# A change to a kernel

A Trainium2 kernel in raw Bass. Each change is traced through the code before it is run; then its result is given, and at the end why.

## The inputs

From the reference program:

~~~python
kernel_name = 'mk_conv_seq_d2_conv_nchw128_r2_e094ff'
~~~

The reference program's inputs, by name, type and shape:

~~~text
x: float32 [32, 64, 56, 56]
L0_conv_w1: float32 [64, 64, 3, 3]
L0_conv_gamma1: float32 [64]
L0_conv_beta1: float32 [64]
L0_conv_w2: float32 [64, 64, 3, 3]
L0_conv_gamma2: float32 [64]
L0_conv_beta2: float32 [64]
L1_conv_a: float32 [64]
L1_conv_b: float32 [64]
L1_conv_alpha_table: float32 [32, 8]
L1_conv_mix: float32 [64, 8]
L1_conv_id_gain: float32 [64]
L1_conv_bias: float32 [64]
~~~

## The kernel

This version passes the check below. Parts that the changes do not touch are left out, as marked.

~~~python
from contextlib import ExitStack
import concourse.bass as bass
from concourse import mybir
F32 = mybir.dt.float32
F16 = mybir.dt.float16
BF16 = mybir.dt.bfloat16
I32 = mybir.dt.int32
U16 = mybir.dt.uint16
ALU = mybir.AluOpType
ACT = mybir.ActivationFunctionType
AX = mybir.AxisListType
N, C, H, W = 32, 64, 56, 56
P = 2 * C
PAIRS = N // 2
PX = H * W
HP, WP = H + 2, W + 2
TAPS = 9
ROWS = 8
TILE = ROWS * W
TILES = H // ROWS
EARLY_TILES = 3
EARLY = EARLY_TILES * ROWS + 1
BANK = 512
EPS = 1e-5
SPLIT = 64.0
K = 32
R = 8
CHUNK = PX // 2
CHUNKS = 2 * PAIRS
SUB = CHUNK // 4
QUADS = 4
TABLES = 5
STEPS = 16
CENTRES = STEPS + 1
T_ABS, T_CUBE, T_SQ, T_LIN, T_VAL = range(TABLES)
SIGN_QUADS = (1, 2, 3)
VECTOR_QUADS = (0,)
GROUP = 32
BUFS = 4
SHIFT = 192.0
POINT = 2.0 ** 25
TOP = 33 * POINT - 128
WIDEN = 256.0
# ... lines 44 to 46 left out
def wait_past(eng, sem, count):
    if not isinstance(count, int) or count > 0:
        eng.wait_ge(sem, count)
def in_front(eng, value):
    number = value if not hasattr(value, "offset") else value.offset * 4
    if not isinstance(number, int):
        eng.to_reg(number)
    return value
def convolutions(nc, sem, keep, wts, par_dram, mix_t, alpha_t, x, y1, y2):
    with ExitStack() as ctx:
        def sb(name, shape, dt=F32):
            return ctx.enter_context(nc.sbuf_tensor(name, shape, dt))
        xin = [sb(f"xin{b}", [P, PX]) for b in range(2)]
        split = [[sb(f"split{b}{i}", [P, HP * WP], F16) for i in range(2)] for b in range(2)]
        yout = [sb(f"yout{b}", [P, PX]) for b in range(2)]
        stats = sb("stats", [P, PAIRS * TILES, 6])
        mv = sb("mv", [P, 2])
        mean2 = sb("mean2", [P, 2])
        tmp = sb("tmp", [P, 8])
# ... lines 66 to 68 left out
        row_scale = sb("row_scale", [P, 2])
        mix_sb = sb("mix_sb", [R, P])
        mix_by_group = sb("mix_by_group", [R, 2, P])
        alpha_sb = sb("alpha_sb", [R, K])
        ident4 = sb("ident4", [P, GROUP])
        ctl = sb("ctl", [P, 3, K + 4])
# ... lines 75 to 83 left out
        dhi16 = sb("dhi16", [P, 2, TABLES, QUADS], F16)
        dhi = sb("dhi", [P, 2, TABLES, QUADS])
        dlo = sb("dlo", [P, 2, TABLES, QUADS])
        acc = ctx.enter_context(nc.psum_tensor("acc", [P, TILES, BANK], F32))
        ps_small = ctx.enter_context(nc.psum_tensor("ps_small", [P, BANK], F32))
        par, cst, avg, thr = keep["par"], keep["cst"], keep["avg"], keep["thr"]
        w_loaded = [sem(f"w_loaded{n}") for n in range(2)]
        small_loaded = sem("small_loaded")
        loaded = [sem(f"x_loaded{b}") for b in range(2)]
        stored = [sem(f"y_stored{b}") for b in range(2)]
        early_loaded = sem("early_x_loaded")
        early_normed = sem("early_normed")
        early_hi = sem("early_hi_done")
        early_lo = sem("early_lo_done")
        w_chain = sem("w_chain")
        w_ready = sem("first_weights_ready")
        second_weights_ready = sem("second_weights_ready")
        pool_chain = sem("pool_chain")
        averaging_ready = sem("averaging_ready")
        table_ready = sem("table_ready")
        steps_ready = sem("steps_ready")
        chain = sem("table_chain")
        borders_clear = sem("borders_clear")
        normed = sem("normed")
        hi_done = sem("hi_done")
        lo_done = sem("lo_done")
        tile_done = sem("tile_done")
        evacuated = sem("evacuated")
        counted = sem("counted")
        tail = sem("bn_chain")
        stats_ready = sem("stats_ready")
        mean_ready = sem("mean_ready")
# ... lines 116 to 120 left out
        half_rounds = PAIRS // 2
        x_first = x[0]
        def inner(t, first, end):
            return t[:, :].rearrange("p (h w) -> p h w", h=HP)[:, 1 + first:1 + end, 1:W + 1]
        def rows(t, first, end):
            return t[:, :].rearrange("p (h w) -> p h w", h=H)[:, first:end, :]
        def pieces(g, conv):
            if isinstance(g, int) and g == conv * PAIRS:
                return ((True, 0, EARLY), (False, EARLY, H))
            return ((False, 0, H),)
        def rounds(eng, conv, body):
            first, last = conv * half_rounds, (conv + 1) * half_rounds - 1
            body(first, first)
            with eng.Fori(first + 1, last) as i:
                body(i, None)
            body(last, last)
        def is_last(n):
            return n in (half_rounds - 1, 2 * half_rounds - 1)
        @block.sync
        def _(sp):
            sp.dma_start(xin[0][:, 0:EARLY * W], x[0][:, 0:EARLY * W]).then_inc(early_loaded, 16)
            for half in range(2):
                sp.dma_start(raw[0][half * C:(half + 1) * C, :], wts[0]).then_inc(w_loaded[0], 16)
            sp.dma_start(xin[0][:, EARLY * W:PX], x[0][:, EARLY * W:PX]).then_inc(loaded[0], 16)
            sp.dma_start(xin[1][:, :], x[1]).then_inc(loaded[1], 16)
            for half in range(2):
                sp.dma_start(raw[1][half * C:(half + 1) * C, :], wts[1]).then_inc(w_loaded[1], 16)
                sp.dma_start(par[half * C:(half + 1) * C, :], par_dram).then_inc(small_loaded, 16)
                sp.dma_start(mix_sb[:, half * C:(half + 1) * C], mix_t).then_inc(small_loaded, 16)
                for g in range(4):
                    sp.dma_start(mix_by_group[:, half, g * GROUP:(g + 1) * GROUP],
                                 mix_t[:, half * GROUP:(half + 1) * GROUP]).then_inc(small_loaded, 16)
            sp.dma_start(alpha_sb[:, :], alpha_t).then_inc(small_loaded, 16)
            def body(i, n, src, dst, base):
                if n == 2 * half_rounds - 1:
                    sp.wait_ge(stored[0], 16 * (half_rounds + 1))
                    for half in range(2):
                        px = slice(half * CHUNK, (half + 1) * CHUNK)
                        sp.dma_start(keep["zbuf"][half][:, :], y2[0][:, px]).then_inc(keep["y_loaded"][half], 16)
                        sp.dma_start(keep["lin"][half][:, :], x_first[:, px]).then_inc(keep["x_loaded"][half], 16)
                for b in range(2):
                    g = 2 * i + b
                    if not is_last(n):
                        following = in_front(sp, src[g + 2 - base])
                        sp.wait_ge(lo_done, 2 * g + 2)
                        sp.dma_start(xin[b][:, :], following).then_inc(loaded[b], 16)
                    place = in_front(sp, dst[g - base])
                    sp.wait_ge(evacuated, 2 * g + 2)
                    sp.dma_start(place, yout[b][:, :]).then_inc(stored[b], 16)
                    if n == half_rounds - 1:
                        sp.wait_ge(lo_done, 2 * g + 2)
                        sp.wait_ge(stored[b], 16)
                        sp.dma_start(xin[b][:, :], y1[b]).then_inc(loaded[b], 16)
            rounds(sp, 0, lambda i, n: body(i, n, x, y1, 0))
            for b in range(2):
                sp.wait_ge(stored[b], 16 * half_rounds)
            rounds(sp, 1, lambda i, n: body(i, n, y1, y2, PAIRS))
            for b in range(2):
                sp.wait_ge(stored[b], 32 * half_rounds)
        @block.gpsimd
        def _(pool):
            done = [0]
            def link(ins):
                done[0] += 1
                ins.then_inc(pool_chain, 1)
                pool.wait_ge(pool_chain, done[0])
            link(pool.memset(avg[:, :], 0.0))
            for base in (0, -C, C):
                link(pool.affine_select(out=avg[:, :], in_=avg[:, :], compare_op=ALU.not_equal, fill=0.5,
                                        base=base, pattern=[[-1, P]], channel_multiplier=1))
            pool.memset(tmp[:, 7:8], 0.0).then_inc(averaging_ready, 1)
            link(pool.memset(ident4[:, :], 0.0))
            for g in range(4):
                link(pool.affine_select(out=ident4[:, :], in_=ident4[:, :], compare_op=ALU.not_equal, fill=1.0,
                                        base=-g * GROUP, pattern=[[-1, GROUP]], channel_multiplier=1))
            link(pool.memset(cst[:, CELL_B:CELL_B + 1], SHIFT - 0.5 + 2.0 ** -10))
            for q in range(QUADS):
                for g in range(4):
                    above = SHIFT + 1 + 2 * (4 * q + g)
                    link(pool.memset(thr[g * GROUP:(g + 1) * GROUP, q:q + 1],
                                     0.5 - above if q in SIGN_QUADS else above))
            pool.wait_ge(w_loaded[1], 32)
            link(pool.tensor_scalar(below[1][:, :], raw[1][:, :], 0.0, None, ALU.is_lt))
            link(pool.tensor_scalar(signs[1][:, :], raw[1][:, :], 0.0, None, ALU.is_gt))
            link(pool.tensor_tensor(signs[1][:, :], signs[1][:, :], below[1][:, :], ALU.subtract))
            pool.wait_ge(w_ready, 2)
            for part in range(2):
                pool.tensor_scalar(keep["w"][1][part][:, :], signs[1][:, :], row_scale[:, part:part + 1],
                                   None, ALU.mult).then_inc(second_weights_ready, 1)
            pool.wait_ge(steps_ready, 1)
            for t in range(TABLES):
                for half in range(2):
                    for q in range(QUADS):
                        for part, d in enumerate((dhi, dlo)):
                            link(pool.tensor_scalar(keep["diag"][part][:, half, t, q, :], ident4[:, :],
                                                    d[:, half, t, q:q + 1], None, ALU.mult))
        @block.scalar
        def _(act):
            def hi_parts(g, b, i, conv):
                if not (isinstance(g, int) and g < 2):
                    act.wait_ge(tile_done, TILES * (g - 1))
                for early, first, end in pieces(g, conv):
                    if early and conv == 0:
                        act.wait_ge(early_loaded, 16)
                    else:
                        act.wait_ge(loaded[b], 16 * i + 16)
                    if conv == 1:
                        act.activation(rows(xin[b], first, end), rows(xin[b], first, end), ACT.Relu,
                                       bias=cst[:, BN1_B:BN1_B + 1],
                                       scale=cst[:, BN1_S:BN1_S + 1]).then_inc(early_normed if early else normed, 1)
                        if early:
                            act.wait_ge(early_normed, 1)
                        else:
                            act.wait_ge(normed, g + 1 - PAIRS)
                    for img in range(2):
                        half = slice(img * C, (img + 1) * C)
                        act.activation(inner(split[b][img], first, end)[half], rows(xin[b], first, end)[half],
                                       ACT.Identity, scale=1.0 / SPLIT).then_inc(early_hi if early else hi_done, 1)
            def evacuate(g, b, i):
                wait_past(act, stored[b], 16 * i)
                wait_past(act, counted, TILES * (g - 1))
                for part, (lo, hi) in enumerate(((0, 4), (4, TILES))):
                    act.wait_ge(tile_done, TILES * g + hi)
                    act.activation(yout[b][:, lo * TILE:hi * TILE].rearrange("p (t x) -> p t x", x=TILE),
                                   acc[:, lo:hi, 0:TILE], ACT.Copy).then_inc(evacuated, 1)
            def convolve(conv):
                start = conv * half_rounds
                hi_parts(2 * start, 0, start, conv)
                def body(i, n):
                    hi_parts(2 * i + 1, 1, i, conv)
                    evacuate(2 * i, 0, i)
                    if not is_last(n):
                        hi_parts(2 * i + 2, 0, i + 1, conv)
                    evacuate(2 * i + 1, 1, i)
                rounds(act, conv, body)
                act.wait_ge(var_ready, conv + 1)
                act.activation(tmp[:, 2:3], tmp[:, 1:2], ACT.Sqrt).then_inc(root_ready, 1)
                act.wait_ge(bn_ready, conv + 1)
                if conv == 1:
                    act.wait_ge(spline_ready, 1)
            act.wait_ge(w_chain, 4)
            act.activation(tmp[:, 5:6], row_scale[:, 0:1], ACT.Identity)
            convolve(0)
            convolve(1)
        @block.vector
        def _(dve):
            count = {w_chain: 0, chain: 0, tail: 0}
            def link(ins, of):
                count[of] += 1
                ins.then_inc(of, 1)
                dve.wait_ge(of, count[of])
            for part in range(2):
                link(dve.memset(row_scale[part * C:(part + 1) * C, part:part + 1], SPLIT), w_chain)
                link(dve.memset(row_scale[part * C:(part + 1) * C, 1 - part:2 - part], 1.0), w_chain)
            for t in (*split[0], *split[1]):
                image = t[:, :].rearrange("p (h w) -> p h w", h=HP)
                dve.memset(image[:, 0:HP:HP - 1, :], 0.0).then_inc(borders_clear, 1)
                dve.memset(image[:, 1:H + 1, 0:WP:WP - 1], 0.0).then_inc(borders_clear, 1)
            dve.wait_ge(w_loaded[0], 32)
            link(dve.tensor_scalar(below[0][:, :], raw[0][:, :], 0.0, None, ALU.is_lt), w_chain)
            link(dve.scalar_tensor_tensor(out=signs[0][:, :], in0=raw[0][:, :], scalar=0.0, in1=below[0][:, :],
                                          op0=ALU.is_gt, op1=ALU.subtract), w_chain)
            for part in range(2):
                dve.tensor_scalar(keep["w"][0][part][:, :], signs[0][:, :], row_scale[:, part:part + 1],
                                  None, ALU.mult).then_inc(w_ready, 1)
            def lo_parts(g, b, conv):
                for early, first, end in pieces(g, conv):
                    for img in range(2):
                        if early:
                            dve.wait_ge(early_hi, 2 * conv + img + 1)
                        else:
                            dve.wait_ge(hi_done, 2 * g + img + 1)
                        half = slice(img * C, (img + 1) * C)
                        other = slice((1 - img) * C, (2 - img) * C)
                        dve.scalar_tensor_tensor(out=inner(split[b][img], first, end)[other],
                                                 in0=inner(split[b][img], first, end)[half], scalar=-SPLIT,
                                                 in1=rows(xin[b], first, end)[half], op0=ALU.mult,
                                                 op1=ALU.add).then_inc(early_lo if early else lo_done, 1)
            def take_stats(g, b, base):
                for t in range(TILES):
                    dve.wait_ge(evacuated, 2 * g + 1 + (t >= 4))
                    dve.bn_stats(stats[:, bass.ds(TILES * (g - base) + t, 1), :],
                                 yout[b][:, t * TILE:(t + 1) * TILE]).then_inc(counted, 1)
            def tables():
                def col(c):
                    return cst[:, c:c + 1]
                def odd(first):
                    return ctl[:, :, first:first + 2 * CENTRES - 1:2]
                dve.wait_ge(table_ready, 1)
                link(dve.tensor_copy(ctl[:, :, 2:K + 2], ps_small[:, 0:3 * K].rearrange("p (l k) -> p l k", l=3)),
                     chain)
                for to, at in ((0, 2), (1, 2), (K + 2, K + 1), (K + 3, K + 1)):
                    link(dve.tensor_copy(ctl[:, :, to:to + 1], ctl[:, :, at:at + 1]), chain)
                link(dve.tensor_reduce(amax[:, :], ctl[:, :, :], AX.X, ALU.max, apply_absolute_value=True), chain)
# ... lines 315 to 345 left out
                link(dve.tensor_tensor(keep["first"][:, :], coef[:, 0, :, 0], halves[:, :], ALU.add), chain)
# ... lines 347 to 365 left out
            def spline_constants():
                def col(c):
                    return cst[:, c:c + 1]
# ... lines 369 to 376 left out
                first = keep["first"][:, T_VAL:T_VAL + 1]
                dve.tensor_tensor(first, first, t, ALU.add).then_inc(spline_ready, 1)
                dve.wait_ge(spline_ready, 1)
            def norm(conv, s, gamma):
                dve.wait_ge(counted, (conv + 1) * PAIRS * TILES)
                dve.bn_aggr(mv[:, :], stats[:, :, :]).then_inc(stats_ready, 1)
                dve.wait_ge(mean_ready, conv + 1)
                link(dve.tensor_copy(mean2[:, :], ps_small[:, 128:130]), tail)
                link(dve.tensor_tensor(tmp[:, 0:1], mv[:, 0:1], mean2[:, 0:1], ALU.subtract), tail)
                link(dve.tensor_tensor(tmp[:, 0:1], tmp[:, 0:1], tmp[:, 0:1], ALU.mult), tail)
                link(dve.tensor_scalar(tmp[:, 0:1], tmp[:, 0:1], EPS, None, ALU.add), tail)
                dve.tensor_tensor(tmp[:, 1:2], tmp[:, 0:1], mean2[:, 1:2], ALU.add).then_inc(var_ready, 1)
                dve.wait_ge(root_ready, conv + 1)
                root, r, t = tmp[:, 2:3], tmp[:, 3:4], tmp[:, 4:5]
# ... lines 391 to 399 left out
            for conv, (s, gamma) in enumerate(((BN1_S, GAMMA1), (BN2_S, GAMMA2))):
                base = conv * PAIRS
                lo_parts(base, 0, conv)
                def body(i, n):
                    lo_parts(2 * i + 1, 1, conv)
                    take_stats(2 * i, 0, base)
                    if not is_last(n):
                        lo_parts(2 * i + 2, 0, conv)
                    take_stats(2 * i + 1, 1, base)
                    if n == 0:
                        tables()
                rounds(dve, conv, body)
                norm(conv, s, gamma)
            spline_constants()
        @block.tensor
        def _(pe):
            def conv_pair(g, b, weights, conv):
                apart = len(pieces(g, conv)) > 1
                if apart:
                    pe.wait_ge(early_lo, 2 * conv + 2)
                else:
                    pe.wait_ge(lo_done, 2 * g + 2)
                for t in range(TILES):
                    if apart and t == EARLY_TILES:
                        pe.wait_ge(lo_done, 2 * g + 2)
                    wait_past(pe, evacuated, 2 * (g - 1) + 1 + (t >= 4))
                    for tap in range(TAPS):
                        dy, dx = divmod(tap, 3)
                        for img in range(2):
                            src_rows = split[b][img][:, :].rearrange("p (h w) -> p h w", h=HP)
                            mm = pe.matmul(acc[img * C:(img + 1) * C, t, 0:TILE],
                                           weights[img][:, tap * C:(tap + 1) * C],
                                           src_rows[:, t * ROWS + dy:t * ROWS + dy + ROWS, dx:dx + W],
                                           start=(tap == 0), stop=(tap == TAPS - 1))
                    mm.then_inc(tile_done, 1)
            pe.wait_ge(w_ready, 2)
            pe.wait_ge(borders_clear, 8)
            for conv in range(2):
                def body(i, n):
                    for b in range(2):
                        conv_pair(2 * i + b, b, keep["w"][conv], conv)
                    if n == 0:
                        pe.wait_ge(small_loaded, 13 * 16)
                        for l, mix in enumerate((mix_sb[:, :], mix_by_group[:, 0, :], mix_by_group[:, 1, :])):
                            mm = pe.matmul(ps_small[:, l * K:(l + 1) * K], mix, alpha_sb[:, :], start=True, stop=True)
                        mm.then_inc(table_ready, 1)
                rounds(pe, conv, body)
                pe.wait_ge(stats_ready, conv + 1)
                if conv == 0:
                    pe.wait_ge(averaging_ready, 1)
                    pe.wait_ge(second_weights_ready, 2)
                pe.matmul(ps_small[:, 128:130], avg[:, :], mv[:, :], start=True, stop=True).then_inc(mean_ready, 1)
def spline(nc, sem, keep, y2, x, out):
    with ExitStack() as ctx:
        def sb(name, shape, dt=F32):
            return ctx.enter_context(nc.sbuf_tensor(name, shape, dt))
        place, lin = keep["zbuf"], keep["lin"]
# ... lines 457 to 462 left out
        tab = [ctx.enter_context(nc.psum_tensor(f"tab{s}", [P, 4, BANK], F32)) for s in range(2)]
        cst, par, thr, first = keep["cst"], keep["par"], keep["thr"], keep["first"]
        y_loaded, x_loaded = keep["y_loaded"], keep["x_loaded"]
        copied = [sem(f"cell_copied{b}") for b in range(2)]
        stored = [sem(f"out_stored{b}") for b in range(BUFS)]
# ... lines 468 to 476 left out
        table_ready = sem("table_summed")
# ... lines 478 to 483 left out
        def cc(c):
            return cst[:, c:c + 1]
        def quarters(t):
            return t[:, :].rearrange("p (q x) -> p q x", q=4)
        def summed(i, b, t):
            return tab[(b + t) % 2][:, :, 0:SUB]
        def rounds(eng, body):
            def four(i, n):
                for b in range(BUFS):
                    body(i, b, n)
            last = CHUNKS // BUFS - 1
            four(0, 0)
            with eng.Fori(1, last) as i:
                four(i, None)
            four(last, last)
        def exists(n, b):
            return n is None or 0 <= BUFS * n + b < CHUNKS
        @block.sync
        def _(sp):
            def part(t, i, b):
                return in_front(sp, t[2 * i + b // 2][:, (b % 2) * CHUNK:(b % 2 + 1) * CHUNK])
            def load(i, b):
                c = BUFS * i + b
                ysrc = part(y2, i, b)
                xsrc = part(x, i, b)
                before, free = in_front(sp, c - 1), in_front(sp, 16 * (i + b // BUFS))
                wait_past(sp, offset_ready, before)
                wait_past(sp, cell_ready, before)
                sp.dma_start(place[b % 2][:, :], ysrc).then_inc(y_loaded[b % 2], 16)
                wait_past(sp, stored[b % BUFS], free)
                sp.dma_start(lin[b % BUFS][:, :], xsrc).then_inc(x_loaded[b % BUFS], 16)
            def spread(i, b):
                c = BUFS * i + b
                made, used = in_front(sp, c + 1), in_front(sp, len(VECTOR_QUADS) * (c - 1))
                used_signs = in_front(sp, len(SIGN_QUADS) * (c - 1))
                sp.wait_ge(cell_ready, made)
                wait_past(sp, mask_ready, used)
                wait_past(sp, sign_mask_ready, used_signs)
                for g in range(4):
                    for j in range(4):
                        sp.dma_start(cell4[b % 2][g * GROUP:(g + 1) * GROUP, j, :],
                                     cell[b % 2][j * GROUP:(j + 1) * GROUP, :]).then_inc(copied[b % 2], 16)
            def store(i, b):
                dst = part(out, i, b)
                made = in_front(sp, BUFS * i + b + 1)
                sp.wait_ge(whole, made)
                sp.dma_start(dst, lin[b % BUFS][:, :]).then_inc(stored[b % BUFS], 16)
            spread(0, 0)
            load(0, 2)
            spread(0, 1)
            def body(i, b, n):
                if exists(n, b - 1):
                    store(i, b - 1)
                if exists(n, b + 3):
                    load(i, b + 3)
                if exists(n, b + 2):
                    spread(i, b + 2)
            rounds(sp, body)
            store(CHUNKS // BUFS - 1, BUFS - 1)
            for b in range(BUFS):
                sp.wait_ge(stored[b], 16 * (CHUNKS // BUFS))
        @block.scalar
        def _(act):
            def position(i, b):
                act.wait_ge(sum_ready, BUFS * i + b + 1)
                act.activation(place[b % 2][:, :], lin[b % BUFS][:, :], ACT.Identity, bias=cc(U_B),
                               scale=cc(U_S)).then_inc(place_ready, 1)
            def cells(i, b):
                act.wait_ge(fixed_ready, BUFS * i + b + 1)
                wait_past(act, copied[b % 2], 256 * (2 * i + b // 2))
                upper = place[b % 2][:, :].bitcast(U16)[:, 1:2 * CHUNK:2]
                act.activation(cell[b % 2][:, :], upper, ACT.Identity, bias=cc(CELL_B),
                               scale=2.0 ** -9).then_inc(cell_ready, 1)
            def sides(i, b):
                c = BUFS * i + b
                act.wait_ge(offset_ready, c + 1)
                wait_past(act, cubes_ready, c)
                act.activation(side[:, :], offset[b % 2][:, :], ACT.Abs, scale=1 / POINT).then_inc(side_ready, 1)
            def sign_mask(i, b, q):
                act.wait_ge(copied[b % 2], 256 * (2 * i + b // 2 + 1))
                wait_past(act, table_ready, TABLES * (BUFS * i + b - 1))
                act.activation(mask[b % 2][q][:, :, :], cell4[b % 2][:, :, :], ACT.Sign,
                               bias=thr[:, q:q + 1]).then_inc(sign_mask_ready, 1)
            position(0, 0)
            position(0, 1)
            cells(0, 0)
            sign_mask(0, 0, SIGN_QUADS[0])
            sign_mask(0, 0, SIGN_QUADS[1])
            cells(0, 1)
            sign_mask(0, 0, SIGN_QUADS[2])
            sides(0, 0)
            def body(i, b, n):
                following, after = exists(n, b + 1), exists(n, b + 2)
                if following:
                    sign_mask(i, b + 1, SIGN_QUADS[0])
                if after:
                    position(i, b + 2)
                if following:
                    sign_mask(i, b + 1, SIGN_QUADS[1])
                if after:
                    cells(i, b + 2)
                if following:
                    sign_mask(i, b + 1, SIGN_QUADS[2])
                    sides(i, b + 1)
            rounds(act, body)
        @block.vector
        def _(dve):
            def total(i, b):
                dve.wait_ge(y_loaded[b % 2], 16 * (2 * i + b // 2 + 1))
                dve.wait_ge(x_loaded[b % BUFS], 16 * (i + b // BUFS + 1))
                dve.scalar_tensor_tensor(out=lin[b % BUFS][:, :], in0=place[b % 2][:, :], scalar=cc(BN2_S),
                                         in1=lin[b % BUFS][:, :], op0=ALU.mult, op1=ALU.add).then_inc(sum_ready, 1)
            def fixed(i, b):
                dve.wait_ge(place_ready, BUFS * i + b + 1)
                dve.tensor_scalar(place[b % 2][:, :].bitcast(I32), place[b % 2][:, :], cc(U_LO), cc(U_HI), ALU.max,
                                  ALU.min).then_inc(fixed_ready, 1)
# ... lines 600 to 610 left out
            def masks(i, b):
                dve.wait_ge(copied[b % 2], 256 * (2 * i + b // 2 + 1))
                wait_past(dve, table_ready, TABLES * (BUFS * i + b - 1))
                for q in VECTOR_QUADS:
                    dve.tensor_scalar(mask[b % 2][q][:, :, :], cell4[b % 2][:, :, :], thr[:, q:q + 1], None,
                                      ALU.is_ge).then_inc(mask_ready, 1)
            def base(t):
                return first[:, t:t + 1]
            def used(i, b, t):
                return TABLES * (BUFS * i + b) + t + 1
            def side_product(i, b):
                dve.wait_ge(side_ready, BUFS * i + b + 1)
                dve.wait_ge(table_ready, used(i, b, T_ABS))
                dve.scalar_tensor_tensor(out=quarters(side), in0=summed(i, b, T_ABS), scalar=base(T_ABS),
                                         in1=quarters(side), op0=ALU.add, op1=ALU.mult).then_inc(table_used, 1)
            def cube_product(i, b):
                dve.wait_ge(offset_ready, BUFS * i + b + 1)
                wait_past(dve, whole, BUFS * i + b)
                dve.wait_ge(table_ready, used(i, b, T_CUBE))
                dve.scalar_tensor_tensor(out=quarters(poly), in0=summed(i, b, T_CUBE), scalar=base(T_CUBE),
                                         in1=quarters(offset[b % 2]), op0=ALU.add, op1=ALU.mult).then_inc(table_used, 1)
            def both_cubes(i, b):
                dve.wait_ge(table_used, used(i, b, T_CUBE))
                dve.scalar_tensor_tensor(out=poly[:, :], in0=poly[:, :], scalar=1 / POINT, in1=side[:, :],
                                         op0=ALU.mult, op1=ALU.add).then_inc(cubes_ready, 1)
            def add_table(i, b, t, made):
                dve.wait_ge(made, BUFS * i + b + 1)
                dve.wait_ge(table_ready, used(i, b, t))
                dve.scalar_tensor_tensor(out=quarters(poly), in0=summed(i, b, t), scalar=base(t),
                                         in1=quarters(poly), op0=ALU.add, op1=ALU.add).then_inc(table_used, 1)
            def times_offset(i, b, t, done):
                dve.wait_ge(table_used, used(i, b, t))
                dve.scalar_tensor_tensor(out=poly[:, :], in0=offset[b % 2][:, :], scalar=1 / POINT, in1=poly[:, :],
                                         op0=ALU.mult, op1=ALU.mult).then_inc(done, 1)
# ... lines 645 to 657 left out
            def body(i, b, n):
                previous, following, after = exists(n, b - 1), exists(n, b + 1), exists(n, b + 2)
                if previous:
                    add_table(i, b - 1, T_VAL, slope_ready)
                if after:
                    total(i, b + 2)
                if previous:
                    finish(i, b - 1)
                side_product(i, b)
                if after:
                    fixed(i, b + 2)
                    linear(i, b + 2)
                if following:
                    offsets(i, b + 1)
                cube_product(i, b)
                if following:
                    masks(i, b + 1)
                both_cubes(i, b)
                add_table(i, b, T_SQ, cubes_ready)
                times_offset(i, b, T_SQ, square_ready)
                add_table(i, b, T_LIN, square_ready)
                times_offset(i, b, T_LIN, slope_ready)
# ... lines 680 to 684 left out
        def _(pe):
            def table(i, b, t):
                c = BUFS * i + b
                wait_past(pe, table_used, TABLES * c + t - 1)
                for q in range(QUADS):
                    if t == 0 and q in SIGN_QUADS:
                        pe.wait_ge(sign_mask_ready, len(SIGN_QUADS) * c + SIGN_QUADS.index(q) + 1)
                    elif t == 0:
                        pe.wait_ge(mask_ready, len(VECTOR_QUADS) * c + VECTOR_QUADS.index(q) + 1)
                    for sub in range(4):
                        for part in range(2):
                            for j in range(4):
                                mm = pe.matmul(tab[(b + t) % 2][j * GROUP:(j + 1) * GROUP, sub, 0:SUB],
                                               keep["diag"][part][:, j % 2, t, q, :],
                                               mask[b % 2][q][:, j, sub * SUB:(sub + 1) * SUB],
                                               start=(q == 0 and part == 0),
                                               stop=(q == QUADS - 1 and part == 1))
                mm.then_inc(table_ready, 1)
            def body(i, b, n):
                for t in range(TABLES):
                    table(i, b, t)
            rounds(pe, body)
def build(nc, x, w1, w2, par_dram, mix_t, alpha_t, out):
    y1 = nc.dram_tensor("y1_scratch", (PAIRS, P, PX), F32).ap()
    y2 = nc.dram_tensor("y2_scratch", (PAIRS, P, PX), F32).ap()
    x_pairs = x.rearrange("(j a) c h w -> j (a c) (h w)", a=2)
    out_pairs = out.rearrange("(j a) c h w -> j (a c) (h w)", a=2)
    with ExitStack() as ctx:
        def sb(name, shape, dt=F32):
            return ctx.enter_context(nc.sbuf_tensor(name, shape, dt))
        def sem(name):
            return ctx.enter_context(nc.semaphore(name))
# ... lines 717 to 719 left out
            "avg": sb("avg", [P, P]),
            "thr": sb("thr", [P, QUADS]),
            "first": sb("first", [P, TABLES]),
# ... lines 723 to 731 left out
def kernel(x, L0_conv_w1, L0_conv_gamma1, L0_conv_beta1, L0_conv_w2, L0_conv_gamma2, L0_conv_beta2,
# ... lines 733 to 746 left out
    args = [nc.dram_tensor("in_" + name, a.shape, F32, kind="ExternalInput").ap() for name, a in arrays.items()]
    out = nc.dram_tensor("out", (N, C, H, W), F32, kind="ExternalOutput").ap()
# ... lines 749 to 752 left out
~~~

## The check

Each version is built for the chip and then run in the instruction-level simulator with its race detector on. The run must end, and the outputs must be finite and agree with the reference within bounds. A version can fail by a data race, a semaphore race, a deadlock, NaN or inf, wrong values, a read of memory that it has not written, or a refusal by the build. The simulator fills memory that was never written with NaN and refuses most reads of bytes that still belong to an earlier tile. The race detector takes semaphore waits and drains, with what follows from them, as order. Queue order serves between TensorE's matmuls and transposes, except in the row-tile case below; on another engine it does not order a compute instruction's write after an earlier compute instruction's read, whatever the distance. It also counts as data races, when nothing orders them, two engines on one PSUM bank and 32-partition quadrant, reads included; two matmuls from different row tiles of one tiling mode into one bank and quadrant; and two Pool instructions in which different Q7 cores both read or both write the same 16 partitions, the cores being counted from each operand's start partition. A wait on an engine's compute instruction covers its earlier compute instructions. Most reads of SBUF or PSUM bytes last written under another tensor's name are refused, padding included.

## Change 1, to the kernel above

~~~diff
--- before.py
+++ after.py
@@ -15,11 +15,15 @@
 PX = H * W
 HP, WP = H + 2, W + 2
 TAPS = 9
-ROWS = 8
+ROWS = 7
 TILE = ROWS * W
-TILES = H // ROWS
-EARLY_TILES = 3
-EARLY = EARLY_TILES * ROWS + 1
+TILES = 4
+BANDS = 2
+BAND = H // BANDS
+EARLY_TILES = 2
+EARLY_ROWS = ((0, 15), (27, 43))
+LATE_ROWS = ((15, 27), (43, H))
+COUNTS = 2 * TILES
 BANK = 512
 EPS = 1e-5
 SPLIT = 64.0
@@ -57,9 +61,9 @@
         def sb(name, shape, dt=F32):
             return ctx.enter_context(nc.sbuf_tensor(name, shape, dt))
         xin = [sb(f"xin{b}", [P, PX]) for b in range(2)]
-        split = [[sb(f"split{b}{i}", [P, HP * WP], F16) for i in range(2)] for b in range(2)]
+        split = [[sb(f"split{b}{part}", [P, HP * WP], F16) for part in range(2)] for b in range(2)]
         yout = [sb(f"yout{b}", [P, PX]) for b in range(2)]
-        stats = sb("stats", [P, PAIRS * TILES, 6])
+        stats = sb("stats", [P, PAIRS * COUNTS, 6])
         mv = sb("mv", [P, 2])
         mean2 = sb("mean2", [P, 2])
         tmp = sb("tmp", [P, 8])
@@ -84,14 +88,15 @@
         dhi16 = sb("dhi16", [P, 2, TABLES, QUADS], F16)
         dhi = sb("dhi", [P, 2, TABLES, QUADS])
         dlo = sb("dlo", [P, 2, TABLES, QUADS])
-        acc = ctx.enter_context(nc.psum_tensor("acc", [P, TILES, BANK], F32))
-        ps_small = ctx.enter_context(nc.psum_tensor("ps_small", [P, BANK], F32))
+        acc = ctx.enter_context(nc.psum_tensor("acc", [P, 2 * TILES, BANK], F32))
+        ps_small = acc[:, 2 * TILES - 1, TILE:BANK]
         par, cst, avg, thr = keep["par"], keep["cst"], keep["avg"], keep["thr"]
         w_loaded = [sem(f"w_loaded{n}") for n in range(2)]
         small_loaded = sem("small_loaded")
         loaded = [sem(f"x_loaded{b}") for b in range(2)]
         stored = [sem(f"y_stored{b}") for b in range(2)]
         early_loaded = sem("early_x_loaded")
+        late_loaded = sem("late_x_loaded")
         early_normed = sem("early_normed")
         early_hi = sem("early_hi_done")
         early_lo = sem("early_lo_done")
@@ -101,6 +106,8 @@
         pool_chain = sem("pool_chain")
         averaging_ready = sem("averaging_ready")
         table_ready = sem("table_ready")
+        table_copied = sem("table_copied")
+        tile_begun = sem("tile_begun")
         steps_ready = sem("steps_ready")
         chain = sem("table_chain")
         borders_clear = sem("borders_clear")
@@ -126,8 +133,14 @@
             return t[:, :].rearrange("p (h w) -> p h w", h=H)[:, first:end, :]
         def pieces(g, conv):
             if isinstance(g, int) and g == conv * PAIRS:
-                return ((True, 0, EARLY), (False, EARLY, H))
-            return ((False, 0, H),)
+                return [(True, first, end) for first, end in EARLY_ROWS] + [(False, first, end) for first, end in LATE_ROWS]
+            return [(False, 0, H)]
+        def parts_of(g, conv):
+            return len(pieces(g, conv)) // 2 or 1
+        def late(g, conv):
+            return g + 1 + (conv + 1)
+        def by_band(t):
+            return t[:, :].rearrange("p (r x) -> p r x", r=2)
         def rounds(eng, conv, body):
             first, last = conv * half_rounds, (conv + 1) * half_rounds - 1
             body(first, first)
@@ -138,10 +151,12 @@
             return n in (half_rounds - 1, 2 * half_rounds - 1)
         @block.sync
         def _(sp):
-            sp.dma_start(xin[0][:, 0:EARLY * W], x[0][:, 0:EARLY * W]).then_inc(early_loaded, 16)
+            for first, end in EARLY_ROWS:
+                sp.dma_start(xin[0][:, first * W:end * W], x[0][:, first * W:end * W]).then_inc(early_loaded, 16)
             for half in range(2):
                 sp.dma_start(raw[0][half * C:(half + 1) * C, :], wts[0]).then_inc(w_loaded[0], 16)
-            sp.dma_start(xin[0][:, EARLY * W:PX], x[0][:, EARLY * W:PX]).then_inc(loaded[0], 16)
+            for first, end in LATE_ROWS:
+                sp.dma_start(xin[0][:, first * W:end * W], x[0][:, first * W:end * W]).then_inc(late_loaded, 16)
             sp.dma_start(xin[1][:, :], x[1]).then_inc(loaded[1], 16)
             for half in range(2):
                 sp.dma_start(raw[1][half * C:(half + 1) * C, :], wts[1]).then_inc(w_loaded[1], 16)
@@ -151,9 +166,10 @@
                     sp.dma_start(mix_by_group[:, half, g * GROUP:(g + 1) * GROUP],
                                  mix_t[:, half * GROUP:(half + 1) * GROUP]).then_inc(small_loaded, 16)
             sp.dma_start(alpha_sb[:, :], alpha_t).then_inc(small_loaded, 16)
-            def body(i, n, src, dst, base):
+            def body(i, n, src, dst, conv):
+                base = conv * PAIRS
                 if n == 2 * half_rounds - 1:
-                    sp.wait_ge(stored[0], 16 * (half_rounds + 1))
+                    sp.wait_ge(stored[0], 32 * (half_rounds + 1))
                     for half in range(2):
                         px = slice(half * CHUNK, (half + 1) * CHUNK)
                         sp.dma_start(keep["zbuf"][half][:, :], y2[0][:, px]).then_inc(keep["y_loaded"][half], 16)
@@ -162,21 +178,25 @@
                     g = 2 * i + b
                     if not is_last(n):
                         following = in_front(sp, src[g + 2 - base])
-                        sp.wait_ge(lo_done, 2 * g + 2)
+                        used = in_front(sp, late(g, conv))
+                        sp.wait_ge(lo_done, used)
                         sp.dma_start(xin[b][:, :], following).then_inc(loaded[b], 16)
-                    place = in_front(sp, dst[g - base])
-                    sp.wait_ge(evacuated, 2 * g + 2)
-                    sp.dma_start(place, yout[b][:, :]).then_inc(stored[b], 16)
+                    place = dst[g - base].rearrange("(a c) (h x) -> h c a x", a=2, h=BANDS)
+                    places = [in_front(sp, place[band]) for band in range(BANDS)]
+                    done = in_front(sp, 2 * g + 2)
+                    sp.wait_ge(evacuated, done)
+                    for band in range(BANDS):
+                        sp.dma_start(places[band], by_band(yout[b])[band * C:(band + 1) * C]).then_inc(stored[b], 16)
                     if n == half_rounds - 1:
-                        sp.wait_ge(lo_done, 2 * g + 2)
-                        sp.wait_ge(stored[b], 16)
+                        sp.wait_ge(lo_done, late(g, conv))
+                        sp.wait_ge(stored[b], 32)
                         sp.dma_start(xin[b][:, :], y1[b]).then_inc(loaded[b], 16)
             rounds(sp, 0, lambda i, n: body(i, n, x, y1, 0))
             for b in range(2):
-                sp.wait_ge(stored[b], 16 * half_rounds)
-            rounds(sp, 1, lambda i, n: body(i, n, y1, y2, PAIRS))
+                sp.wait_ge(stored[b], 32 * half_rounds)
+            rounds(sp, 1, lambda i, n: body(i, n, y1, y2, 1))
             for b in range(2):
-                sp.wait_ge(stored[b], 32 * half_rounds)
+                sp.wait_ge(stored[b], 64 * half_rounds)
         @block.gpsimd
         def _(pool):
             done = [0]
@@ -203,7 +223,6 @@
             link(pool.tensor_scalar(below[1][:, :], raw[1][:, :], 0.0, None, ALU.is_lt))
             link(pool.tensor_scalar(signs[1][:, :], raw[1][:, :], 0.0, None, ALU.is_gt))
             link(pool.tensor_tensor(signs[1][:, :], signs[1][:, :], below[1][:, :], ALU.subtract))
-            pool.wait_ge(w_ready, 2)
             for part in range(2):
                 pool.tensor_scalar(keep["w"][1][part][:, :], signs[1][:, :], row_scale[:, part:part + 1],
                                    None, ALU.mult).then_inc(second_weights_ready, 1)
@@ -221,28 +240,31 @@
                     act.wait_ge(tile_done, TILES * (g - 1))
                 for early, first, end in pieces(g, conv):
                     if early and conv == 0:
-                        act.wait_ge(early_loaded, 16)
+                        act.wait_ge(early_loaded, 32)
+                    elif isinstance(g, int) and g == 0:
+                        act.wait_ge(late_loaded, 32)
                     else:
-                        act.wait_ge(loaded[b], 16 * i + 16)
+                        act.wait_ge(loaded[b], 16 * i + 16 * b)
                     if conv == 1:
                         act.activation(rows(xin[b], first, end), rows(xin[b], first, end), ACT.Relu,
                                        bias=cst[:, BN1_B:BN1_B + 1],
                                        scale=cst[:, BN1_S:BN1_S + 1]).then_inc(early_normed if early else normed, 1)
                         if early:
-                            act.wait_ge(early_normed, 1)
+                            act.wait_ge(early_normed, 1 + EARLY_ROWS.index((first, end)))
+                        elif (first, end) in LATE_ROWS:
+                            act.wait_ge(normed, 1 + LATE_ROWS.index((first, end)))
                         else:
-                            act.wait_ge(normed, g + 1 - PAIRS)
-                    for img in range(2):
-                        half = slice(img * C, (img + 1) * C)
-                        act.activation(inner(split[b][img], first, end)[half], rows(xin[b], first, end)[half],
-                                       ACT.Identity, scale=1.0 / SPLIT).then_inc(early_hi if early else hi_done, 1)
+                            act.wait_ge(normed, g + 2 - PAIRS)
+                    act.activation(inner(split[b][0], first, end), rows(xin[b], first, end),
+                                   ACT.Identity, scale=1.0 / SPLIT).then_inc(early_hi if early else hi_done, 1)
             def evacuate(g, b, i):
-                wait_past(act, stored[b], 16 * i)
-                wait_past(act, counted, TILES * (g - 1))
-                for part, (lo, hi) in enumerate(((0, 4), (4, TILES))):
-                    act.wait_ge(tile_done, TILES * g + hi)
-                    act.activation(yout[b][:, lo * TILE:hi * TILE].rearrange("p (t x) -> p t x", x=TILE),
-                                   acc[:, lo:hi, 0:TILE], ACT.Copy).then_inc(evacuated, 1)
+                wait_past(act, stored[b], 32 * i)
+                wait_past(act, counted, COUNTS * (g - 1))
+                for part in range(2):
+                    act.wait_ge(tile_done, TILES * g + 2 * part + 2)
+                    act.activation(yout[b][:, :].rearrange("p (r k x) -> p k r x", r=2, k=TILES)[:, 2 * part:2 * part + 2],
+                                   acc[:, 4 * part:4 * part + 4, 0:TILE].rearrange("p (k r) x -> p k r x", r=2),
+                                   ACT.Copy).then_inc(evacuated, 1)
             def convolve(conv):
                 start = conv * half_rounds
                 hi_parts(2 * start, 0, start, conv)
@@ -258,7 +280,7 @@
                 act.wait_ge(bn_ready, conv + 1)
                 if conv == 1:
                     act.wait_ge(spline_ready, 1)
-            act.wait_ge(w_chain, 4)
+            act.wait_ge(w_chain, 1)
             act.activation(tmp[:, 5:6], row_scale[:, 0:1], ACT.Identity)
             convolve(0)
             convolve(1)
@@ -269,9 +291,8 @@
                 count[of] += 1
                 ins.then_inc(of, 1)
                 dve.wait_ge(of, count[of])
-            for part in range(2):
-                link(dve.memset(row_scale[part * C:(part + 1) * C, part:part + 1], SPLIT), w_chain)
-                link(dve.memset(row_scale[part * C:(part + 1) * C, 1 - part:2 - part], 1.0), w_chain)
+            for part, scale in enumerate((SPLIT, 1.0)):
+                link(dve.memset(row_scale[:, part:part + 1], scale), w_chain)
             for t in (*split[0], *split[1]):
                 image = t[:, :].rearrange("p (h w) -> p h w", h=HP)
                 dve.memset(image[:, 0:HP:HP - 1, :], 0.0).then_inc(borders_clear, 1)
@@ -285,30 +306,31 @@
                                   None, ALU.mult).then_inc(w_ready, 1)
             def lo_parts(g, b, conv):
                 for early, first, end in pieces(g, conv):
-                    for img in range(2):
-                        if early:
-                            dve.wait_ge(early_hi, 2 * conv + img + 1)
-                        else:
-                            dve.wait_ge(hi_done, 2 * g + img + 1)
-                        half = slice(img * C, (img + 1) * C)
-                        other = slice((1 - img) * C, (2 - img) * C)
-                        dve.scalar_tensor_tensor(out=inner(split[b][img], first, end)[other],
-                                                 in0=inner(split[b][img], first, end)[half], scalar=-SPLIT,
-                                                 in1=rows(xin[b], first, end)[half], op0=ALU.mult,
-                                                 op1=ALU.add).then_inc(early_lo if early else lo_done, 1)
+                    if early:
+                        dve.wait_ge(early_hi, 2 * conv + 1 + EARLY_ROWS.index((first, end)))
+                    elif (first, end) in LATE_ROWS:
+                        dve.wait_ge(hi_done, late(g, conv) - 1 + LATE_ROWS.index((first, end)))
+                    else:
+                        dve.wait_ge(hi_done, late(g, conv))
+                    dve.scalar_tensor_tensor(out=inner(split[b][1], first, end), in0=inner(split[b][0], first, end),
+                                             scalar=-SPLIT, in1=rows(xin[b], first, end), op0=ALU.mult,
+                                             op1=ALU.add).then_inc(early_lo if early else lo_done, 1)
             def take_stats(g, b, base):
-                for t in range(TILES):
-                    dve.wait_ge(evacuated, 2 * g + 1 + (t >= 4))
-                    dve.bn_stats(stats[:, bass.ds(TILES * (g - base) + t, 1), :],
-                                 yout[b][:, t * TILE:(t + 1) * TILE]).then_inc(counted, 1)
+                for t in range(COUNTS):
+                    part, r, k = t // 4, t // 2 % 2, t // 4 * 2 + t % 2
+                    dve.wait_ge(evacuated, 2 * g + 1 + part)
+                    own = slice((r * TILES + k) * TILE, (r * TILES + k + 1) * TILE)
+                    dve.bn_stats(stats[:, bass.ds(COUNTS * (g - base) + t, 1), :], yout[b][:, own]).then_inc(counted, 1)
+            def copy_table():
+                dve.wait_ge(table_ready, 1)
+                dve.tensor_copy(ctl[:, :, 2:K + 2],
+                                ps_small[:, 0:3 * K].rearrange("p (l k) -> p l k", l=3)).then_inc(table_copied, 1)
             def tables():
                 def col(c):
                     return cst[:, c:c + 1]
                 def odd(first):
                     return ctl[:, :, first:first + 2 * CENTRES - 1:2]
-                dve.wait_ge(table_ready, 1)
-                link(dve.tensor_copy(ctl[:, :, 2:K + 2], ps_small[:, 0:3 * K].rearrange("p (l k) -> p l k", l=3)),
-                     chain)
+                dve.wait_ge(table_copied, 1)
                 for to, at in ((0, 2), (1, 2), (K + 2, K + 1), (K + 3, K + 1)):
                     link(dve.tensor_copy(ctl[:, :, to:to + 1], ctl[:, :, at:at + 1]), chain)
                 link(dve.tensor_reduce(amax[:, :], ctl[:, :, :], AX.X, ALU.max, apply_absolute_value=True), chain)
@@ -378,10 +400,10 @@
                 dve.tensor_tensor(first, first, t, ALU.add).then_inc(spline_ready, 1)
                 dve.wait_ge(spline_ready, 1)
             def norm(conv, s, gamma):
-                dve.wait_ge(counted, (conv + 1) * PAIRS * TILES)
+                dve.wait_ge(counted, (conv + 1) * PAIRS * COUNTS)
                 dve.bn_aggr(mv[:, :], stats[:, :, :]).then_inc(stats_ready, 1)
                 dve.wait_ge(mean_ready, conv + 1)
-                link(dve.tensor_copy(mean2[:, :], ps_small[:, 128:130]), tail)
+                link(dve.tensor_copy(mean2[:, :], ps_small[:, 96:98]), tail)
                 link(dve.tensor_tensor(tmp[:, 0:1], mv[:, 0:1], mean2[:, 0:1], ALU.subtract), tail)
                 link(dve.tensor_tensor(tmp[:, 0:1], tmp[:, 0:1], tmp[:, 0:1], ALU.mult), tail)
                 link(dve.tensor_scalar(tmp[:, 0:1], tmp[:, 0:1], EPS, None, ALU.add), tail)
@@ -403,6 +425,8 @@
                 def body(i, n):
                     lo_parts(2 * i + 1, 1, conv)
                     take_stats(2 * i, 0, base)
+                    if n == 0:
+                        copy_table()
                     if not is_last(n):
                         lo_parts(2 * i + 2, 0, conv)
                     take_stats(2 * i + 1, 1, base)
@@ -413,24 +437,41 @@
             spline_constants()
         @block.tensor
         def _(pe):
+            def spline_tables():
+                pe.wait_ge(small_loaded, 13 * 16)
+                pe.wait_ge(evacuated, 2)
+                for l, mix in enumerate((mix_sb[:, :], mix_by_group[:, 0, :], mix_by_group[:, 1, :])):
+                    mm = pe.matmul(ps_small[:, l * K:(l + 1) * K], mix, alpha_sb[:, :], start=True, stop=True)
+                mm.then_inc(table_ready, 1)
             def conv_pair(g, b, weights, conv):
                 apart = len(pieces(g, conv)) > 1
                 if apart:
                     pe.wait_ge(early_lo, 2 * conv + 2)
                 else:
-                    pe.wait_ge(lo_done, 2 * g + 2)
-                for t in range(TILES):
-                    if apart and t == EARLY_TILES:
-                        pe.wait_ge(lo_done, 2 * g + 2)
-                    wait_past(pe, evacuated, 2 * (g - 1) + 1 + (t >= 4))
+                    pe.wait_ge(lo_done, late(g, conv))
+                with_tables = isinstance(g, int) and g == 1
+                for k in range(TILES):
+                    if apart and k == EARLY_TILES:
+                        pe.wait_ge(lo_done, late(g, conv))
+                    if with_tables and k == 1:
+                        spline_tables()
+                    if with_tables and k == TILES - 1:
+                        pe.wait_ge(table_copied, 1)
+                    wait_past(pe, evacuated, 2 * (g - 1) + 1 + (k >= 2))
+                    pe.sem_inc(tile_begun, 1)
                     for tap in range(TAPS):
                         dy, dx = divmod(tap, 3)
-                        for img in range(2):
-                            src_rows = split[b][img][:, :].rearrange("p (h w) -> p h w", h=HP)
-                            mm = pe.matmul(acc[img * C:(img + 1) * C, t, 0:TILE],
-                                           weights[img][:, tap * C:(tap + 1) * C],
-                                           src_rows[:, t * ROWS + dy:t * ROWS + dy + ROWS, dx:dx + W],
-                                           start=(tap == 0), stop=(tap == TAPS - 1))
+                        for part in range(2):
+                            image = split[b][part][:, :].rearrange("p (h w) -> p h w", h=HP)
+                            for r in range(2):
+                                own = slice(r * C, (r + 1) * C)
+                                for band in range(BANDS):
+                                    first = band * BAND + k * ROWS + dy
+                                    mm = pe.matmul(acc[band * C:(band + 1) * C, 2 * k + r, 0:TILE],
+                                                   weights[part][own, tap * C:(tap + 1) * C],
+                                                   image[own, first:first + ROWS, dx:dx + W],
+                                                   start=(tap == 0 and part == 0),
+                                                   stop=(tap == TAPS - 1 and part == 1))
                     mm.then_inc(tile_done, 1)
             pe.wait_ge(w_ready, 2)
             pe.wait_ge(borders_clear, 8)
@@ -438,17 +479,12 @@
                 def body(i, n):
                     for b in range(2):
                         conv_pair(2 * i + b, b, keep["w"][conv], conv)
-                    if n == 0:
-                        pe.wait_ge(small_loaded, 13 * 16)
-                        for l, mix in enumerate((mix_sb[:, :], mix_by_group[:, 0, :], mix_by_group[:, 1, :])):
-                            mm = pe.matmul(ps_small[:, l * K:(l + 1) * K], mix, alpha_sb[:, :], start=True, stop=True)
-                        mm.then_inc(table_ready, 1)
                 rounds(pe, conv, body)
                 pe.wait_ge(stats_ready, conv + 1)
                 if conv == 0:
                     pe.wait_ge(averaging_ready, 1)
                     pe.wait_ge(second_weights_ready, 2)
-                pe.matmul(ps_small[:, 128:130], avg[:, :], mv[:, :], start=True, stop=True).then_inc(mean_ready, 1)
+                pe.matmul(ps_small[:, 96:98], avg[:, :], mv[:, :], start=True, stop=True).then_inc(mean_ready, 1)
 def spline(nc, sem, keep, y2, x, out):
     with ExitStack() as ctx:
         def sb(name, shape, dt=F32):
~~~

### Trace

1. Hunks in order.
- Constants: ROWS 7, TILE 392, TILES 4, two 28-row bands, early and late row lists, COUNTS 8.
- `split` is renamed by part; `stats` has PAIRS*8 entries.
- `acc` takes 8 banks; `ps_small` becomes bank 7, columns 392 to 511.
- New semaphores: `late_loaded`, `table_copied`, `tile_begun`.
- Helpers `pieces`, `late`, `by_band`, `parts_of`.
- SP: split early/late loads, banded stores, `stored` counting 32 per image pair.
- Pool: `pool.wait_ge(w_ready, 2)` is removed.
- ScalarE: one hi write per piece; evacuation through a four-dimensional view; `w_chain` wait 4 becomes 1.
- VectorE: two full-height `row_scale` memsets; lo parts go to `split[b][1]`; stats per (r, k); `copy_table` is separate.
- TensorE: tables moved into g = 1; new matmul loop; mean at columns 96:98.

2. Do the counts of `hi_done` and `lo_done` match `late`? `late(g, conv)` is g + conv + 2. For g = 0 two late pieces bring the count to 2, and late is 2. For g = 1 it is 3 and 3. Conv 0 ends at 17; g = 16 brings 19, and `late(16, 1)` is 19; g = 17 gives 20. The per-piece waits are 1 and 2, then 18 and 19. `early_hi` is 1, 2, then 3, 4. `normed` is 1, 2 for g = 16 and 3 for g = 17, equal to `g + 2 - PAIRS`. All agree.

3. Does `act.wait_ge(loaded[b], 16 * i + 16 * b)` fit? `loaded[0]` no longer counts image pair 0, which uses `late_loaded` at 32. For g = 2, i = 1, the wait is 16, the first load. For g = 1 it is 16. For g = 16, i = 8, it is 128: seven loads for g = 2 to 14 plus the `y1[0]` load. Correct.

4. Do the early rows cover tiles k = 0 and 1? Band 0 reads padded rows 0 to 15, image rows up to 14: (0, 15) covers them. Band 1 reads padded rows 28 to 43, image rows 27 to 42: (27, 43) covers them. The padding comes from the border memsets, behind `pe.wait_ge(borders_clear, 8)`.

5. Do row tiles collide in PSUM? `acc[band * C:(band + 1) * C, 2 * k + r, 0:TILE]` with `own` at partitions r*64 puts row tile 0 in even banks and row tile 64 in odd banks, for every image pair. Bands use separate quadrants. The Trainium skill's PSUM page says that `first_mm` clears the bank over the written quadrants; each (bank, band) has one starting matmul, at tap 0 and part 0. The accumulation groups do not clear each other.

6. Is bank 7 shared safely with `ps_small`? At g = 1, k = 1, `pe.wait_ge(evacuated, 2)` means that pair 0 has left bank 7. The tables use columns 392 to 487. VectorE copies them after `table_ready`, and k = 3 waits on `table_copied`. ScalarE's part 1 read of banks 4 to 7 needs `tile_done` 8, after that. The mean matmul follows `stats_ready`, hence every evacuation. Its read by VectorE precedes `lo_parts(16)`, whose `early_lo` TensorE awaits. These bank accesses are ordered.

7. Can `copy_table` deadlock? VectorE does `lo_parts(1)`, `take_stats(0)`, then waits for `table_ready`. TensorE at g = 1 needs `lo_done` 3, already issued by VectorE, 13 small loads (2 + 2 + 8 + 1), and `evacuated` 2, which depends only on pair 0. No cycle forms.

8. Are stores and evacuations ordered? `evacuate` waits `stored[b]` at 32*i, which is all stores out of that `yout`, and `counted` at 8*(g-1), which covers pair g-2. The view "p (r k x) -> p k r x" over 3136 = 2*4*392 matches banks 2k + r. The store view `h c a x` gives [64, 2, 1568], like `by_band`. At n = 7, `stored[b]` at 32 has already been passed through `evacuated`, since ScalarE waited 224 first. No ambiguous wait appears here.

9. `avg` joins partitions c and c ± 64, which are now the two bands of a channel with equal counts, so the mean and variance formula still holds. The weights, duplicated in both halves, are scaled by 64 for hi and 1 for lo, matching `1.0 / SPLIT` and `-SPLIT`.

10. `pe.sem_inc(tile_begun, 1)` has no printed waiter, so it orders nothing and gates nothing.

11. ScalarE's warm-up reads `row_scale[:, 0:1]` after `w_chain` 1. The first memset, `row_scale[:, 0:1]`, makes that increment and now covers all partitions, so this read is ordered.

12. What did the removed Pool wait protect? Pool still runs `pool.tensor_scalar(keep["w"][1][part][:, :], signs[1][:, :], row_scale[:, part:part + 1], ...)`. The writer is VectorE: `link(dve.memset(row_scale[:, part:part + 1], scale), w_chain)`. Previously `w_ready` at 2 came from VectorE instructions after those memsets, which ordered the read.

13. Does some other path remain? Pool's waits up to that read are its own `pool_chain` and `pool.wait_ge(w_loaded[1], 32)`. The latter is raised by SP DMAs of `raw[1]`. SP issues these before any wait on a compute engine: every preceding SP line in the block is a `dma_start` without a wait. So nothing from VectorE reaches Pool. `averaging_ready` is raised by Pool itself, and `steps_ready` is awaited only afterwards. The Pool block is printed through this point, so no left-out line inside it supplies a wait. The overview in the Trainium skill says engines run in parallel and synchronise only through semaphores.

14. Could timing excuse it? The memsets are early and short while Pool first waits for DMA and three operations on `raw[1]`, so the value read is probably 64 or 1. The check, however, counts between two engines only waits and drains, with what follows from them, as order. A VectorE write and a Pool read of the same `row_scale` bytes have neither between them, for both part 0 and part 1. This is a data race on every schedule.

15. Ranking: the other changed counts, banks and shapes closed on printed lines; left-out parts of `build` and `tables` are not needed. The unordered read of `row_scale` is certain and arises during weight preparation, before any wrong output could be compared. The forecast is that the race detector reports Pool's read against VectorE's memset.

Verdict before the run: it fails with a data race (chance of passing: 4 in 100).

### Result

The version failed with a data race.

~~~text
RaceCondition: Single-core race (core 0)
READ(row_scale) without proper synchronization with prior op WRITE(row_scale) which is DVE instruction #1, but this READ is only synchronized with DVE instructions through #0.
Prior Instruction I-709 : DVE Memset out=[dt.float32@row_scale_set:[[2, 128], [1, 1]]] mode=Const constant=1115684864  update:S[w_chain]++1
Current Instruction I-319 :  PL TensorScalarPtr wait:S[pool_chain]>=29 out=[dt.float16@w1_0_set:[[576, 128], [1, 576]]] in=[dt.float32@w_signs1_set:[[576, 128], [1, 576]], dt.float32@row_scale_set:[[2, 128], [1, 1]]] op0=AluOpType.mult reverse0=False op1=AluOpType.bypass reverse1=False apply_transpose=False is_tensor_scalar_addr=False is_scalar_tensor_tensor=False is_tensor_tensor_scan=False negate_second_output=False  update:S[second_weights_ready]++1
~~~

## Trying a fix

Steps 12 to 14 found this fault. Pool's I-319 reads `row_scale` with only its own wait on `pool_chain` at 29. VectorE's memset I-709, value 64, raises `w_chain`. Part 1 reads the second memset, so Pool needs `w_chain` at 2, without waiting for the first weights.

~~~diff
--- before.py
+++ after.py
@@ -224,4 +224,5 @@
             link(pool.tensor_scalar(signs[1][:, :], raw[1][:, :], 0.0, None, ALU.is_gt))
             link(pool.tensor_tensor(signs[1][:, :], signs[1][:, :], below[1][:, :], ALU.subtract))
+            pool.wait_ge(w_chain, 2)
             for part in range(2):
                 pool.tensor_scalar(keep["w"][1][part][:, :], signs[1][:, :], row_scale[:, part:part + 1],
~~~

The two full-height memsets are the first two increments of `w_chain`, so a count of 2 orders both Pool reads. Increments 3 and 4 follow VectorE's own wait at 2, so they do not make the new wait ambiguous. The memsets wait for nothing outside VectorE, which excludes a deadlock. The remaining risk is a fault the first one hid, in the bank 7 sharing or the new counts; recounting those found none. Chance of passing: 88 in 100.

The patched version passed the check.

The run confirms that `pool.wait_ge(w_chain, 2)` cures the race in the simulator; the patched version was not run on a chip. It orders both Pool reads after the memsets and gives up only Pool's freedom to run ahead of them.

The cause's "only its own wait on `pool_chain` at 29" leaves out `pool.wait_ge(w_loaded[1], 32)`, which SP's loads raise.

## Why change 1 failed

The deciding rule is the Trainium skill's, from its overview: engines run in parallel and synchronise only through semaphores. In the passing kernel the protection was `pool.wait_ge(w_ready, 2)`, because VectorE raised `w_ready` after all `row_scale` memsets and their chain waits.

A chip is exposed too: nothing in the failing version keeps Pool from reading unset scales, although VectorE is probably early enough. No chip run is shown.

The trace in hindsight. The forecast was right, and by the real cause. Steps 12 and 13 decided it: the removed wait was matched to the bytes it guarded, and Pool's remaining waits were listed.

Step 14 is false where it counts "three operations on `raw[1]`": two read `raw[1]`; the third, `tensor_tensor`, reads `signs[1]` and `below[1]`. The conclusion stands. That step's "probably 64 or 1" is a guess about timing. Step 7 is too narrow where it says that `evacuated` 2 "depends only on pair 0": ScalarE runs `hi_parts` for pair 1, with its wait on `loaded[1]`, before `evacuate` of pair 0. That wait is met by a load that SP issues before its first wait, so there is still no cycle.

The message names the 64.0 column; that the 1.0 column races as well follows from the code and is not reported. The patched version, which adds one wait and nothing else, passed, so the check found no fault in the new counts, banks and shapes either. No run tested those hunks one by one. The verdict did not rest on left-out lines.

To carry over. When a change removes a cross-engine wait, list every operand that the instructions behind it read or write, not just the one the wait seems named for. For each one that another engine writes, or that another engine reads where they write, or that lies in a PSUM bank and 32-partition quadrant which another engine accesses, reads included, find another path of waits that orders the two accesses.
